# A change to a kernel

A Trainium2 kernel in raw Bass. Each change is traced through the code before it is run; then its result is given, and at the end why.

## The inputs

From the reference program:

~~~python
kernel_name = 'mk_dlrm_tower_d1_rec_r8_524a89'
~~~

The reference program's inputs, by name, type and shape:

~~~text
dense_ctx: float32 [512, 16]
ids: int32 [512, 39]
tbl_0: float32 [1250, 16]
tbl_1: float32 [1250, 16]
tbl_2: float32 [125000, 16]
tbl_3: float32 [1250, 16]
tbl_4: float32 [1250, 16]
tbl_5: float32 [125000, 16]
tbl_6: float32 [125000, 16]
tbl_7: float32 [12500, 16]
tbl_8: float32 [125000, 16]
tbl_9: float32 [1000, 16]
tbl_10: float32 [1000, 16]
tbl_11: float32 [125000, 16]
tbl_12: float32 [1000, 16]
tbl_13: float32 [1250, 16]
tbl_14: float32 [1000, 16]
tbl_15: float32 [12500, 16]
tbl_16: float32 [1250, 16]
tbl_17: float32 [125000, 16]
tbl_18: float32 [1000, 16]
tbl_19: float32 [12500, 16]
tbl_20: float32 [12500, 16]
tbl_21: float32 [12500, 16]
tbl_22: float32 [1000, 16]
tbl_23: float32 [12500, 16]
tbl_24: float32 [12500, 16]
tbl_25: float32 [1000, 16]
tbl_26: float32 [12500, 16]
tbl_27: float32 [1000, 16]
tbl_28: float32 [125000, 16]
tbl_29: float32 [1000, 16]
tbl_30: float32 [1000, 16]
tbl_31: float32 [1250, 16]
tbl_32: float32 [1000, 16]
tbl_33: float32 [1250, 16]
tbl_34: float32 [12500, 16]
tbl_35: float32 [1250, 16]
tbl_36: float32 [1250, 16]
tbl_37: float32 [1000, 16]
tbl_38: float32 [12500, 16]
W_top1: float32 [400, 512]
b_top1: float32 [512]
W_top2: float32 [512, 256]
b_top2: float32 [256]
W_top3: float32 [256, 1]
L0_rec_w0: float32 [1521, 128]
L0_rec_w1: float32 [4992, 128]
L0_rec_w2: float32 [4992, 128]
L0_rec_b0: float32 [128]
L0_rec_b1: float32 [128]
L0_rec_b2: float32 [128]
~~~

## The kernel

This version passes the check below. Parts that the changes do not touch are left out, as marked.

~~~python
import concourse.bass as bass
import numpy as np
from concourse import mybir
from contextlib import ExitStack
FIELDS = 39
EMB = 16
BATCH = 512
UNITS = 128
TOP1, TOP2 = 512, 256
CB = 32
CHUNKS = BATCH // CB
ROWS = CB * EMB
COLS = 128
TILES = ROWS // COLS
GATHERS = 10
SLOT_FIELDS = 128 // CB
LAST_SLOTS = FIELDS * CB - (GATHERS - 1) * 128
OFFSETS = (FIELDS + 1) // 2
PER_TILE = 128 // FIELDS
PAIR_OFFSETS = list(range(2, OFFSETS))
PAIR_TILES = len(PAIR_OFFSETS) // PER_TILE
PAIR_ROWS = PER_TILE * FIELDS
EXTRA = 128 - PAIR_ROWS
EXTRA_PAIRS = [(0, 0, 1, FIELDS - 1), (2, 2 * EXTRA, 2 * EXTRA + 1, 2 * EXTRA - 1)]
SQUARES = PAIR_TILES
PAIR_GROUPS = [[0, 1], [2, 3], [4, 5], [6]]
NP = len(PAIR_GROUPS)
PICKED = 3
SCRATCH_FIELDS = FIELDS + 5 * SLOT_FIELDS
DMA_SCRATCH = 4096
PER_BANK = 4
A_BANKS = 5
BANKS = -(-FIELDS // PER_BANK)
D_BANKS = BANKS - A_BANKS
A_FIELDS = A_BANKS * PER_BANK - 1
D_FIELDS = FIELDS - A_FIELDS
ADDS = A_BANKS - 1
LEFT = (D_FIELDS - 3, D_FIELDS - 2)
TOTAL = (D_FIELDS - 4) % PER_BANK
MERGES = 3
A_RING, D_RING = 2, 3
SUMS = 5
LEAD = 7
PATTERN = ["D", "A"] * 5
JOBS = []
for _it in range(CHUNKS + 1):
    JOBS += [(1, _it, _q) for _q in range(TILES)] if _it < CHUNKS else []
    JOBS += [(2, _it - 1, _q) for _q in range(TILES)] if _it else []
NJ = len(JOBS)
JOB_AT = {j: n for n, j in enumerate(JOBS)}
def step_at(it, q):
    return JOB_AT[(1, it, q) if q < TILES else (2, it - 1, q - TILES)]
FINISHES = [(0, 0, None, None), (0, 1, (0, 3), (0, 16)), (1, 0, (step_at(1, 0), 3), (step_at(1, 1), 0))]
for _it in range(1, CHUNKS + 1):
    if _it >= 2:
        _q = 0 if _it < CHUNKS else TILES
        FINISHES.append((2, _it - 2, (step_at(_it, _q), 3), (step_at(_it, _q + 1), 3)))
    if _it < CHUNKS - 1:
        FINISHES.append((0, _it + 1, (step_at(_it, 3), 0), (step_at(_it, 3), 14)))
    if _it < CHUNKS:
        FINISHES.append((1, _it, (step_at(_it, 4), 3), (step_at(_it, 5), 3 if _it < CHUNKS - 1 else 1)))
FINISHES.append((2, CHUNKS - 1, None, None))
FINISH_NO = {(k, c): f for f, (k, c, _, _) in enumerate(FINISHES)}
NORMS = [([(0, 0)], None, None, None), ([(0, 1)], (1, 1), (1, 0), (1, 4)),
         ([(1, 0)], (step_at(1, 1), 3), (step_at(1, 1), 1), (step_at(1, 1), 9))]
for _it in range(1, CHUNKS + 1):
    if _it < CHUNKS - 1:
        NORMS.append(([(0, _it + 1)], (step_at(_it, 4), 1), (step_at(_it, 4), 0), (step_at(_it, 4), 6)))
    _items = [(1, _it)] if _it < CHUNKS else []
    _items += [(2, _it - 2)] if _it >= 2 else []
    if _it == CHUNKS - 1:
        NORMS.append((_items, (step_at(_it, 5), 4), (step_at(_it, 5), 1), (step_at(_it, 5), 9)))
    elif _it < CHUNKS:
        NORMS.append((_items, (step_at(_it, 7), 7), (step_at(_it, 7), 3), (step_at(_it + 1, 0), 2)))
    else:
        NORMS.append((_items, (step_at(_it, 5), 7), (step_at(_it, 5), 3), (step_at(_it, 6), 2)))
NORMS.append(([(2, CHUNKS - 1)], None, None, None))
HALVES_AT = {}
for _b, (_items, _, _, _at) in enumerate(NORMS):
    for _k, _c in _items:
        if _at and _k < 2:
            if _c == (1 if _k == 0 else 0):
                HALVES_AT[_k + 1, _c] = (1, 3) if _k == 0 else (step_at(1, 1), 4)
            else:
                HALVES_AT[_k + 1, _c] = (step_at(_c - 1, 5), 0) if _k == 0 else \
                    (step_at(_c + 1, 1), 0) if _c < CHUNKS - 1 else (step_at(_c, 5), 3)
NORM_NO = {item: b for b, (items, _, _, _) in enumerate(NORMS) for item in items}
PAIRS_AT, SQUARES_AT, PAIR_MATMULS_AT = {}, {}, {}
for _c in range(1, CHUNKS):
    _it = _c - 1
    if _it == 0:
        _made = []
        _summed = {(0, 0): [0, 1], (0, 2): [2, 3], (0, 4): [4, 5], (0, 6): [6]}
    else:
        _i = [step_at(_it, q) for q in range(3)]
        if _it == 1:
            _made = [(_i[0], 2), (_i[0], 12), (_i[1], 8), (_i[2], 2)]
            _summed = {(_i[0], 5): [0], (_i[0], 8): [1]}
        else:
            _last = step_at(_it - 1, 7)
            _made = [(_last, 4), (_i[0], 12), (_i[1], 8), (_i[2], 2)]
            _summed = {(_last, 8): [0], (_i[0], 2): [1]}
        _summed.update({(_i[0], 9): [2], (_i[1], 4): [3], (_i[1], 9): [4], (_i[2], 2): [5], (_i[2], 8): [6]})
    if _it:
        SQUARES_AT[step_at(_it, 1), 3] = _c
    PAIRS_AT.update({at: (_c, p) for p, at in enumerate(_made)})
    PAIR_MATMULS_AT.update({at: (_c, tiles) for at, tiles in _summed.items()})
SQ = 32
OVER = FIELDS - SQ
TURNS_AT = {((0, 12) if _c == 1 else (step_at(_c - 1, 2), 9)): _c for _c in range(1, CHUNKS)}
W_LOADS = {1: [(0, 16), (16, 28), (28, 39)], 2: [(0, 14), (14, 27), (27, 39)]}
W_PIECES = {1: [(0, 16), (16, 28), (28, 39)], 2: [(0, 7), (7, 14), (14, 21), (21, 27), (27, 33), (33, 39)]}
GATHERS_BEFORE = 7
W2_LOADS_FIRST, W2_FIRST = 1, 2
W2_HIGH_AT = {(1, 1): 2, (1, 2): 3, (2, 1): 4, (2, 2): 5}
W2_LOW_AT = {(1, 14): 2, (2, 10): 3, (3, 10): 4, (4, 8): 5}
CTX_ROWS = 2 * 32 + EMB
CTX_STEP = step_at(5, 0)
TOP_AT = {(NJ - 1, 2): 0, (NJ - 1, 4): 1, (NJ - 1, 6): 2}
FEATURE_AT = [0, BATCH, 2 * BATCH + CB]
def cin_kernel(nc, idx_in, base_in, table, ctx_t, w0a, w0b, w1, w2, b0, b1, b2,
               w_top1, b_top1, w_top2, b_top2, w_top3, out):
    f32, f32r, i32 = mybir.dt.float32, mybir.dt.float32r, mybir.dt.int32
    ALU, ACT, AX = mybir.AluOpType, mybir.ActivationFunctionType, mybir.AxisListType
    F32_MAX = float(np.finfo(np.float32).max)
    scratch = nc.dram_tensor("x_scratch", [CHUNKS, SCRATCH_FIELDS * CB, EMB], f32, kind="Internal").ap()
    with ExitStack() as ctx:
        def sb(name, shape, dt=f32):
            return ctx.enter_context(nc.sbuf_tensor(name, shape, dt))
        def pb(name):
            return ctx.enter_context(nc.psum_tensor(name, [128, 512], f32))
        def sem(name):
            return ctx.enter_context(nc.semaphore(name))
# ... lines 134 to 136 left out
        gathered = sb("gathered", [128, 2, GATHERS, EMB])
        x_pairs = sb("x_pairs", [128, PAIR_TILES + 2, ROWS])
        x_rot = x_pairs[:, 0:PAIR_TILES, :]
        x_reps = [x_pairs[:, PAIR_TILES + i, :] for i in range(2)]
        x_rep = x_reps[0]
        z0 = sb("z0", [128, PAIR_TILES + 1, ROWS])
        w0_sb = sb("w0_sb", [128, PAIR_TILES + 1, UNITS])
        z0s = sb("z0s", [PAIR_ROWS, ROWS], f32r)
        w0s = sb("w0s", [PAIR_ROWS, UNITS], f32r)
        low_rows = sb("low_rows", [128, 2])
        ones = sb("ones", [128, 128])
# ... lines 148 to 166 left out
        turns = scaled[0:FIELDS, 1, 0:PICKED, :]
# ... lines 168 to 182 left out
        bank_a = [pb(f"bank_a{n}") for n in range(A_RING)]
        bank_d = [pb(f"bank_d{n}") for n in range(D_RING)]
        acc0 = pb("acc0")
        turned = pb("turned")
# ... lines 187 to 196 left out
        bias_loaded = sem("bias_loaded")
        w_loaded = {k: [sem(f"w{k}_loaded{part}") for part in range(len(W_LOADS[k]))] for k in (1, 2)}
        w_hi_made = {k: sem(f"w{k}_hi_made") for k in (1, 2)}
        w_lo_made = {k: sem(f"w{k}_lo_made") for k in (1, 2)}
        ones_made = sem("ones_made")
        identity_made = sem("identity_made")
        low_rows_set = sem("low_rows_set")
        w0s_hi_made = sem("w0s_hi_made")
        w0s_made = sem("w0s_made")
        x_squared = sem("x_squared")
        squares_hi_made = sem("squares_hi_made")
        twice_made = sem("twice_made")
        turns_made = sem("turns_made")
        picked = sem("picked")
        pairs_made = sem("pairs_made")
        pairs_summed = sem("pairs_summed")
        x_sq_loaded = sem("x_sq_loaded")
        x_col_made = sem("x_col_made")
        a_ready = sem("a_ready")
        a_scaled = sem("a_scaled")
        a_added = sem("a_added")
        d_ready = sem("d_ready")
        d_added = sem("d_added")
        merged = sem("merged")
        turn_done = sem("turn_done")
        biased = sem("biased")
        squared = sem("squared")
        values_summed = sem("values_summed")
        squares_summed = sem("squares_summed")
        norm_done = sem("norm_done")
        root_done = sem("root_done")
# ... lines 228 to 232 left out
        h_ready = sem("h_ready")
        prev_made = {k: sem(f"prev{k}_made") for k in (1, 2)}
        prev_hi_made = {k: sem(f"prev{k}_hi_made") for k in (1, 2)}
        prev_lo_made = {k: sem(f"prev{k}_lo_made") for k in (1, 2)}
        top_loaded = sem("top_loaded")
        lows_of_made = sem("lows_of_made")
        ctx_cleared = sem("ctx_cleared")
        ctx_hi_made = sem("ctx_hi_made")
        ctx_made = sem("ctx_made")
        top_bias_loaded = sem("top_bias_loaded")
        h1_ps = sem("h1_ps")
        h1_done = sem("h1_done")
        h2_ps = sem("h2_ps")
        h2_done = sem("h2_done")
        y_ps = sem("y_ps")
        y_done = sem("y_done")
        y_stored = sem("y_stored")
        PAIR_LOADS = [2 * PER_TILE + 3, 2 * PER_TILE + 3, PER_TILE, 0]
        NOT_LOADED = [PER_TILE + 2, 1, 0, 0]
        R_STEPS = 4
        TOP_LOADS = 2 * 3 + 2
        def a_fields_of(a):
            return min(PER_BANK, A_FIELDS - a * PER_BANK)
        def d_fields_of(d):
            return min(PER_BANK, D_FIELDS - d * PER_BANK)
        def d_count(n, d):
            return n * D_FIELDS + min(PER_BANK * (d + 1), D_FIELDS)
        def gathered_by(c):
            return 16 * GATHERS * (c // 2 + 1)
        def x_of(c, q, m):
            part, at = (0, m) if m < SQ else (1, m - OVER)
            return x_col[:, c % 3, part, q, at:at + 1]
        def load_rows(queue, c, p, to, first, dims):
            rows = scratch[c, :, :].rearrange("(m b) e -> m (b e)", b=CB)
            at = rows[first:first + 1, :]
            queue.dma_start(to, bass.AP(at.tensor, at.offset, dims + [[1, ROWS]])).then_inc(pairs_loaded[p], 16)
        def load_reps(queue, c, p):
            for kk in range(PER_TILE):
                load_rows(queue, c, p, x_reps[p][kk * FIELDS:(kk + 1) * FIELDS, :], 0, [[ROWS, FIELDS]])
            load_rows(queue, c, p, x_reps[p][PAIR_ROWS:128, :], EXTRA_PAIRS[p][1], [[2 * ROWS, EXTRA]])
        def load_partners(queue, c, p):
            tiles = [i for i in PAIR_GROUPS[p] if c or i >= PICKED]
            if tiles:
                for kk in range(PER_TILE):
                    load_rows(queue, c, p, x_rot[kk * FIELDS:(kk + 1) * FIELDS, tiles[0]:tiles[0] + len(tiles), :],
                              PAIR_OFFSETS[PER_TILE * tiles[0] + kk], [[ROWS, FIELDS], [PER_TILE * ROWS, len(tiles)]])
            if p < 2:
                tile, _, *partners = EXTRA_PAIRS[p]
                for i, partner in enumerate(partners):
                    if tile + i in tiles:
                        load_rows(queue, c, p, x_rot[PAIR_ROWS:128, tile + i, :], partner, [[2 * ROWS, EXTRA]])
        def load_squares(queue, c):
            rows = scratch[c, :, :].rearrange("(m b) e -> m (b e)", b=CB)
            for part in range(2):
                at = rows[part * OVER:part * OVER + 1, :]
                queue.dma_start(x_sq[:, part, :, :],
                                bass.AP(at.tensor, at.offset, [[SQ, COLS // SQ], [ROWS, SQ], [COLS, TILES], [1, SQ]])
                                ).then_inc(x_sq_loaded, 16)
        def squares_landed(c):
            return 16 * 2 * (c + 1)
        def pairs_landed(c, p):
            return 16 * ((c + 1) * PAIR_LOADS[p] - NOT_LOADED[p])
        raws = {1: w1, 2: w2}
        def load_raw(queue, k, part):
            lo, hi = W_LOADS[k][part]
            queue.dma_start(w_raw[k][:, lo:hi, :], raws[k][:, lo:hi, :]).then_inc(w_loaded[k][part], 16)
        def bdim(ap):
            return ap.rearrange("p (b e) -> p b e", e=EMB)
        def feature_columns(items):
            k, c = items[0]
            first = h[:, FEATURE_AT[k] + c * CB:FEATURE_AT[k] + (c + 1) * CB]
            ats = [FEATURE_AT[k] + c * CB for k, c in items]
            steps = {b - a for a, b in zip(ats, ats[1:])} or {CB}
            assert len(steps) == 1
            return bass.AP(first.tensor, first.offset, [first.ap[0], [steps.pop(), len(items)], [1, CB]])
        block = ctx.enter_context(nc.Block())
        @block.gpsimd
        def _(pool):
            def make_rows(c):
                nc.gpsimd.tensor_tensor(out=idx[:, c % 2, :], in0=ids_sb[:, c * GATHERS:(c + 1) * GATHERS],
                                        in1=base_sb[:, :], op=ALU.add).then_inc(idx_made, 1)
            def start_chunk(c):
                if c >= 2:
                    pool.wait_ge(scratch_stored, (c - 1) * 48)
                pool.wait_ge(idx_made, c + 1)
            def gather(c, j):
                n = 128 if j < GATHERS - 1 else LAST_SLOTS
                nc.gpsimd.indirect_dma_start(
                    out=gathered[0:n, c % 2, j, :], out_offset=None, in_=table[:, :],
                    in_offset=bass.IndirectOffsetOnAxis(ap=idx[0:n, c % 2, j:j + 1], axis=0)
                ).then_inc(gather_done[c % 2], 16)
                if j == GATHERS // 2 and 1 <= c < CHUNKS - 1:
                    pool.wait_ge(gather_done[(c - 1) % 2], gathered_by(c - 1))
                    make_rows(c + 1)
            def add_bank(at):
                n, a = divmod(at, A_BANKS)
                if n >= NJ or a == 0:
                    return
                pool.wait_ge(a_scaled, at + 1)
                if a > 1:
                    pool.wait_ge(a_added, ADDS * n + a - 1)
                w = a_fields_of(a)
                nc.gpsimd.tensor_tensor(out=sums[:, n % SUMS, 0:w, :], in0=sums[:, n % SUMS, 0:w, :],
                                        in1=scaled[:, a - 1, 0:w, :], op=ALU.add).then_inc(a_added, 1)
            def low(k, c):
                pool.wait_ge(prev_hi_made[k], c + 1)
                nc.gpsimd.tensor_tensor(out=prev_lo[k][:, c % 2, :], in0=prev[:, k - 1, :],
                                        in1=prev_hi[k][:, c % 2, :].bitcast(f32),
                                        op=ALU.subtract).then_inc(prev_lo_made[k], 1)
# ... lines 342 to 366 left out
            for n in range(NJ):
                k, c, q = JOBS[n]
                it, place = (c, q) if k == 1 else (c + 1, q + TILES)
                per_step = 3 if it == 0 else 2
                first = place * per_step if it + 2 < CHUNKS else GATHERS
                if it == 0:
                    first += GATHERS_BEFORE
                elif it + 2 < CHUNKS and place == 0:
                    start_chunk(it + 2)
                for a in range(A_BANKS):
                    add_bank(A_BANKS * n + LEAD + a)
                    if 1 <= a <= per_step and first + a - 1 < GATHERS:
                        gather(it + 2, first + a - 1)
                    for item, at in HALVES_AT.items():
                        if at == (n, a):
                            low(*item)
        @block.sync
        def _(sp):
            def store_chunk(c):
                g = gathered[:, c % 2, :, :]
                dst = scratch[c, :, :]
                full = (GATHERS - 1) * 128
                sp.wait_ge(gather_done[c % 2], gathered_by(c))
                sp.dma_start(dst[0:full, :].rearrange("(j p) e -> p j e", p=128),
                             g[:, 0:GATHERS - 1, :]).then_inc(scratch_stored, 16)
                sp.dma_start(dst[full:full + LAST_SLOTS, :].rearrange("(j p) e -> p j e", p=LAST_SLOTS),
                             g[0:LAST_SLOTS, GATHERS - 1:GATHERS, :]).then_inc(scratch_stored, 16)
                sp.dma_start(dst[FIELDS * CB:SCRATCH_FIELDS * CB, :].rearrange("(j p) e -> p j e", p=128),
                             g[:, 0:5, :]).then_inc(scratch_stored, 16)
            sp.dma_start(ids_sb[:, :], idx_in).then_inc(ids_loaded, 16)
            sp.dma_start(base_sb[:, :], base_in).then_inc(ids_loaded, 16)
            store_chunk(0)
            for c in range(CHUNKS):
                sp.wait_ge(scratch_stored, (c + 1) * 48)
                if c:
                    sp.wait_ge(pairs_made, c * NP)
                for p in range(NP - 1):
                    if p < 2:
                        load_reps(sp, c, p)
                    if c:
                        load_partners(sp, c, p)
                if c:
                    sp.wait_ge(x_col_made, c)
                load_squares(sp, c)
                if c == 1:
                    for part in range(W2_LOADS_FIRST, len(W_LOADS[2])):
                        load_raw(sp, 2, part)
                if c + 1 < CHUNKS:
                    store_chunk(c + 1)
                if c == 4:
                    sp.wait_ge(w_lo_made[1], len(W_PIECES[1]))
                    sp.wait_ge(w_lo_made[2], len(W_PIECES[2]))
                    sp.wait_ge(ctx_cleared, 1)
                    for row in range(0, CTX_ROWS, 32):
                        sp.dma_start(top1c_raw[row:row + EMB, :],
                                     w_top1[3 * 128:3 * 128 + EMB, :]).then_inc(top_loaded, 16)
                        sp.dma_start(ctx_raw[row:row + EMB, :], ctx_t).then_inc(top_loaded, 16)
                    sp.dma_start(top1_sb, w_top1[0:3 * 128, :].rearrange("(k p) n -> p k n", p=128)
                                 ).then_inc(top_loaded, 16)
                    sp.dma_start(top2_sb, w_top2.rearrange("(k p) n -> p k n", p=128)).then_inc(top_loaded, 16)
            sp.wait_ge(y_done, 1)
            sp.dma_start(out, y_sb[:, :]).then_inc(y_stored, 16)
            sp.wait_ge(y_stored, 16)
        @block.scalar
        def _(act):
            def split_high(k, piece):
                lo, hi = W_PIECES[k][piece]
                part = [first <= lo < last for first, last in W_LOADS[k]].index(True)
                act.wait_ge(w_loaded[k][part], 16)
                nc.scalar.activation(w_hi[k][:, lo:hi, :], w_raw[k][:, lo:hi, :], ACT.Copy).then_inc(w_hi_made[k], 1)
            def scale_bank(at):
# ... lines 438 to 441 left out
                act.wait_ge(a_ready, at + 1)
                if k == 1 and q == 0 and a == 0:
                    act.wait_ge(x_col_made, c + 1)
                if a == 0:
# ... lines 446 to 456 left out
            def square_x(c):
                act.wait_ge(pairs_loaded[0], pairs_landed(c, 0))
                if c:
                    act.wait_ge(pairs_made, c * NP)
                    act.wait_ge(pairs_summed, c)
                nc.scalar.activation(z0[0:PAIR_ROWS, SQUARES, :], x_rep[0:PAIR_ROWS, :],
                                     ACT.Square).then_inc(x_squared, 1)
                act.wait_ge(x_squared, c + 1)
                nc.scalar.activation(z0s[:, :], z0[0:PAIR_ROWS, SQUARES, :], ACT.Copy).then_inc(squares_hi_made, 1)
            def layer_sums(k):
                return acc0 if k == 0 else turned
            def finish_squares(k, c):
                f = FINISH_NO[k, c]
                if k == 0:
                    act.wait_ge(pairs_summed, c + 1)
                else:
                    act.wait_ge(turn_done, JOB_AT[k, c, TILES - 1] + 1)
                if f:
                    act.wait_ge(squares_summed, f)
                nc.scalar.activation(squares[:, :], layer_sums(k)[:, :], ACT.Square,
                                     bias=bias[:, k:k + 1]).then_inc(squared, 1)
            def finish_values(k, c):
                if c:
                    if k < 2:
                        act.wait_ge(prev_made[k + 1], c)
                    else:
                        act.wait_ge(values_summed, FINISH_NO[k, c - 1] + 1)
                nc.scalar.activation(t[:, k, :], layer_sums(k)[:, :], ACT.Identity,
                                     bias=bias[:, k:k + 1]).then_inc(biased, 1)
            def roots(b):
                ks = [k for k, _ in NORMS[b][0]]
                act.wait_ge(norm_done, b + 1)
                act.wait_ge(root_tried, 1)
                if b:
                    act.wait_ge(r_step, b * R_STEPS)
                nc.scalar.activation(root[:, ks[0]:ks[-1] + 1, :],
                                     norm2[:, ks[0] * CB:(ks[-1] + 1) * CB].rearrange("p (k b) -> p k b", b=CB),
                                     ACT.Sqrt).then_inc(root_done, 1)
            def high(k, c):
                act.wait_ge(prev_made[k], c + 1)
                nc.scalar.activation(prev_hi[k][:, c % 2, :], prev[:, k - 1, :],
                                     ACT.Copy).then_inc(prev_hi_made[k], 1)
# ... lines 499 to 515 left out
            act.wait_ge(twice_made, 1)
            def turned_by(first, dims):
                at = twice[:, first:]
                return bass.AP(at.tensor, at.offset, [at.ap[0]] + dims)
            for tile in range(PICKED):
                assert PAIR_OFFSETS[PER_TILE * tile + 2] == PAIR_OFFSETS[PER_TILE * tile] + 2
                nc.scalar.activation(turns[:, tile, 0:PAIR_ROWS].rearrange("p (k m) -> p k m", m=FIELDS),
                                     turned_by(PAIR_OFFSETS[PER_TILE * tile], [[1, PER_TILE], [1, FIELDS]]),
                                     ACT.Copy).then_inc(turns_made, 1)
            for first, _, *partners in EXTRA_PAIRS:
                for i, partner in enumerate(partners):
                    if first + i < PICKED:
                        nc.scalar.activation(turns[:, first + i, PAIR_ROWS:128], turned_by(partner, [[2, EXTRA]]),
                                             ACT.Copy).then_inc(turns_made, 1)
            act.wait_ge(w0_loaded, 32)
            nc.scalar.activation(w0s[:, :], w0_sb[0:PAIR_ROWS, SQUARES, :], ACT.Copy).then_inc(w0s_hi_made, 1)
            for piece in range(len(W_PIECES[1])):
                split_high(1, piece)
# ... lines 534 to 592 left out
        def _(pe):
            def three_terms(bank, k, c, q, m, count):
                at = slice(q * COLS, (q + 1) * COLS)
                lo, hi = prev_lo[k][:, c % 2, at], prev_hi[k][:, c % 2, at]
                to = bank[:, 0:count * UNITS]
                w_h = w_hi[k][:, m:m + count, :].rearrange("p m u -> p (m u)")
                w_l = w_lo[k][:, m:m + count, :].rearrange("p m u -> p (m u)")
                nc.tensor.matmul(to, lo, w_h, start=True, stop=False)
                nc.tensor.matmul(to, hi, w_l, start=False, stop=False)
                return nc.tensor.matmul(to, hi, w_h, start=False, stop=True)
            def bank_for_act(at):
# ... lines 604 to 607 left out
                if n == 0:
                    m = a * PER_BANK
                    pe.wait_ge(w_lo_made[1], 1 + sum(m >= lo for lo, _ in W_PIECES[1][1:]))
                if (k, c, q) == (2, 0, 0) and a == 0:
                    pe.wait_ge(w_lo_made[2], len(W_PIECES[2]))
                if n == 0 and a == 0:
                    pe.wait_ge(prev_first_lo_made, 1)
                elif a == 0 and q == (1 if (k, c) == (1, 0) else 0):
                    pe.wait_ge(prev_lo_made[k], c + 1)
                if at >= A_RING:
                    pe.wait_ge(a_scaled, at - A_RING + 1)
                three_terms(bank_a[at % A_RING], k, c, q, a * PER_BANK, a_fields_of(a)).then_inc(a_ready, 1)
            def bank_for_dve(n, d):
                k, c, q = JOBS[n]
                at = D_BANKS * n + d
                if n == 0:
                    pe.wait_ge(w_lo_made[1], len(W_PIECES[1]))
                if at >= D_RING:
                    was, bank = divmod(at - D_RING, D_BANKS)
                    if bank == D_BANKS - 1:
                        pe.wait_ge(merged, MERGES * (was + 1))
                    else:
                        pe.wait_ge(d_added, d_count(was, bank))
                three_terms(bank_d[at % D_RING], k, c, q, A_FIELDS + d * PER_BANK,
                            d_fields_of(d)).then_inc(d_ready, 1)
            def turn_sums(n):
                k, c, q = JOBS[n]
                pe.wait_ge(merged, MERGES * (n + 1))
                if q == 0 and n >= TILES:
                    k, c, _ = JOBS[n - 1]
                    pe.wait_ge(biased, FINISH_NO[k, c] + 1)
                nc.tensor.transpose(turned[:, q * COLS:(q + 1) * COLS], sums[:, n % SUMS, TOTAL, :],
                                    identity[:, :]).then_inc(turn_done, 1)
            def pair_matmul(c, tile):
                group = [p for p in range(NP) if tile in PAIR_GROUPS[p]][0]
                if tile == 0 and c:
                    pe.wait_ge(biased, FINISH_NO[0, c - 1] + 1)
                if tile == PAIR_GROUPS[group][0]:
                    pe.wait_ge(pairs_made, c * NP + group + 1)
                rows = 128 if tile <= EXTRA_PAIRS[-1][0] + 1 else PAIR_ROWS
                if tile == SQUARES:
                    nc.tensor.matmul(acc0[:, :], w0s[:, :], z0s[:, :], start=False, stop=True).then_inc(pairs_summed, 1)
                else:
                    nc.tensor.matmul(acc0[:, :], w0_sb[0:rows, tile, :], z0[0:rows, tile, :],
                                     start=(tile == 0), stop=False)
            def norms(b):
                items = NORMS[b][0]
                ks = [k for k, _ in items]
                pe.wait_ge(squares_summed, max(FINISH_NO[item] for item in items) + 1)
                if b:
                    pe.wait_ge(h_ready, b)
                nc.tensor.matmul(norm2[:, ks[0] * CB:(ks[-1] + 1) * CB], ones[:, :],
                                 ssq[:, ks[0]:ks[-1] + 1, :].rearrange("p k b -> p (k b)"),
                                 start=True, stop=True).then_inc(norm_done, 1)
            def pick(tile):
                nc.tensor.matmul(bank_d[tile][:, :], turns[:, tile, :], x_rep[0:FIELDS, :],
                                 start=True, stop=True).then_inc(picked, 1)
            def keep_busy(count):
                for _ in range(count):
                    nc.tensor.matmul(turned[:, :], ones[:, :], w_raw[1][:, 0:4, :].rearrange("p m u -> p (m u)"),
                                     start=True, stop=True)
            pe.wait_ge(identity_made, 1)
            pe.wait_ge(w_loaded[1][0], 16)
            pe.wait_ge(gather_done[0], gathered_by(0))
            keep_busy(3)
            pe.wait_ge(scratch_stored, 48)
            keep_busy(4)
            pe.wait_ge(turns_made, 2 * PICKED)
            pe.wait_ge(pairs_loaded[0], pairs_landed(0, 0))
            for tile in range(PICKED):
                pick(tile)
            pe.wait_ge(w0_folded, 1)
            pe.wait_ge(w0s_made, 1)
            for tile in range(PAIR_TILES + 1):
                pair_matmul(0, tile)
            keep_busy(2)
            norms(0)
            keep_busy(2)
            for at in range(LEAD):
                bank_for_act(at)
            N1, N2 = TOP1 // 128, TOP2 // 128
            tops = [acc0, bank_a[0], bank_a[1], bank_d[0]]
            feats = [(top1c_sb, ctx_sb[:, :])] + \
                    [(top1_sb[:, k, :], h[:, FEATURE_AT[k]:FEATURE_AT[k] + BATCH]) for k in range(3)]
            def top1(n, k):
                w, x = feats[k]
                return nc.tensor.matmul(tops[n][:, :], w[:, n * 128:(n + 1) * 128], x, start=(k == 0), stop=(k == 3))
            for n in range(NJ):
                d = a = 0
                for place, whose in enumerate(PATTERN):
                    if whose == "D":
                        bank_for_dve(n, d)
                        d += 1
                    else:
                        bank_for_act(A_BANKS * n + LEAD + a)
                        a += 1
                    if place == 5 and n:
                        turn_sums(n - 1)
                    if (n, place) in TOP_AT:
                        pe.wait_ge(top_loaded, TOP_LOADS * 16)
                        pe.wait_ge(ctx_made, 2)
                        pe.wait_ge(h_ready, len(NORMS) - 2)
                        pe.wait_ge(biased, FINISH_NO[0, CHUNKS - 1] + 1)
                        top1(0, TOP_AT[n, place])
                    if (n, place) in PAIR_MATMULS_AT:
                        c, tiles = PAIR_MATMULS_AT[n, place]
                        for tile in tiles:
                            pair_matmul(c, tile)
                    for b, (_, at, _, _) in enumerate(NORMS):
                        if at == (n, place):
                            norms(b)
# ... lines 719 to 722 left out
            for k in range(3):
                top1(2, k)
            norms(len(NORMS) - 1)
            pe.wait_ge(d_added, NJ * D_FIELDS)
            for k in range(3):
                top1(3, k)
            pe.wait_ge(h_ready, len(NORMS))
            for n in range(N1):
                top1(n, 3).then_inc(h1_ps, 1)
            pe.wait_ge(top_bias_loaded, 3 * 16)
            for k in range(N1):
                pe.wait_ge(h1_done, k + 1)
                for n in range(N2):
                    mm = nc.tensor.matmul(bank_d[1 + n][:, :], top2_sb[:, k, n * 128:(n + 1) * 128], h1[:, k, :],
                                          start=(k == 0), stop=(k == N1 - 1))
                    if k == N1 - 1:
                        mm.then_inc(h2_ps, 1)
            for k in range(N2):
                pe.wait_ge(h2_done, k + 1)
                mm = nc.tensor.matmul(turned[0:1, :], top3_sb[:, k:k + 1], h2[:, k, :],
                                      start=(k == 0), stop=(k == N2 - 1))
            mm.then_inc(y_ps, 1)
        @block.vector
        def _(dve):
            def split_low(k, piece):
                lo, hi = W_PIECES[k][piece]
                dve.wait_ge(w_hi_made[k], piece + 1)
                nc.vector.tensor_tensor(out=w_lo[k][:, lo:hi, :], in0=w_raw[k][:, lo:hi, :],
                                        in1=w_hi[k][:, lo:hi, :].bitcast(f32),
                                        op=ALU.subtract).then_inc(w_lo_made[k], 1)
            def make_pairs(c, p):
                tiles = PAIR_GROUPS[p]
                count = len(tiles)
                if p == NP - 1:
                    dve.wait_ge(squares_hi_made, c + 1)
                    nc.vector.scalar_tensor_tensor(out=z0s[:, :], in0=z0s[:, :].bitcast(f32),
                                                   scalar=low_rows[0:PAIR_ROWS, 0:1], in1=z0[0:PAIR_ROWS, SQUARES, :],
                                                   op0=ALU.mult, op1=ALU.add).then_inc(pairs_made, 1)
                    return
                dve.wait_ge(pairs_loaded[p], pairs_landed(c, p))
                if c and p == 0:
                    dve.wait_ge(pairs_summed, c)
                rows = 128 if p < 2 else PAIR_ROWS
                if c == 0 and p < 2:
                    for i in tiles:
                        if i < PICKED:
                            dve.wait_ge(picked, i + 1)
                        mult = nc.vector.tensor_tensor(out=z0[:, i, :], in0=bank_d[i][:, :] if i < PICKED else x_rot[:, i, :],
                                                       in1=x_reps[p][:, :], op=ALU.mult)
                    mult.then_inc(pairs_made, 1)
                    return
                nc.vector.tensor_tensor(out=z0[0:rows, tiles[0]:tiles[0] + count, :],
                                        in0=x_reps[min(p, 1)][0:rows, :].unsqueeze(1).to_broadcast([rows, count, ROWS]),
                                        in1=x_rot[0:rows, tiles[0]:tiles[0] + count, :],
                                        op=ALU.mult).then_inc(pairs_made, 1)
            def turn_x(c):
                dve.wait_ge(x_sq_loaded, squares_landed(c))
                if c >= 3:
                    dve.wait_ge(a_scaled, A_BANKS * (JOB_AT[2, c - 3, TILES - 1] + 1))
                nc.vector.transpose(x_col[:, c % 3, :, :, :].rearrange("p k q m -> p (k q m)"),
                                    x_sq[:, :, :, :].rearrange("p k q m -> p (k q m)")).then_inc(x_col_made, 1)
            def taken(n, u):
                d, i = divmod(u, PER_BANK)
                return bank_d[(D_BANKS * n + d) % D_RING][:, i * UNITS:(i + 1) * UNITS]
            def add_field(n, u):
                k, c, q = JOBS[n]
                d, i = divmod(u, PER_BANK)
                if i == 0:
                    dve.wait_ge(d_ready, D_BANKS * n + d + 1)
                if u == 0 and k == 1 and q == 0:
                    dve.wait_ge(x_col_made, c + 1)
                if u < PER_BANK:
                    dve.wait_ge(a_added, ADDS * (n + 1))
                elif u < D_FIELDS - 1:
                    dve.wait_ge(d_added, n * D_FIELDS + u + 1 - PER_BANK)
                else:
                    dve.wait_ge(merged, MERGES * n + 1)
                total = sums[:, n % SUMS, TOTAL if u == D_FIELDS - 1 else u % PER_BANK, :]
                nc.vector.scalar_tensor_tensor(
                    out=taken(n, u) if u in LEFT else total, in0=taken(n, u), scalar=x_of(c, q, A_FIELDS + u),
                    in1=total, op0=ALU.mult, op1=ALU.add).then_inc(d_added, 1)
            def merge(n, step):
                first, second = LEFT
                total = sums[:, n % SUMS, TOTAL, :]
                other = sums[:, n % SUMS, (D_FIELDS - 1) % PER_BANK, :]
                if step == 0:
                    dve.wait_ge(d_added, n * D_FIELDS + first + 1)
                    out, in0, in1 = total, taken(n, first), total
                elif step == 1:
                    dve.wait_ge(d_added, n * D_FIELDS + second + 1)
                    out, in0, in1 = taken(n, second), taken(n, second), other
                else:
                    dve.wait_ge(d_added, (n + 1) * D_FIELDS)
                    dve.wait_ge(merged, MERGES * n + 2)
                    out, in0, in1 = total, taken(n, second), total
                nc.vector.tensor_tensor(out=out, in0=in0, in1=in1, op=ALU.add).then_inc(merged, 1)
            def sum_values(k, c):
                dve.wait_ge(biased, FINISH_NO[k, c] + 1)
                nc.vector.tensor_reduce(dsum[:, k, :], bdim(t[:, k, :]), AX.X, ALU.add).then_inc(values_summed, 1)
            def sum_squares(k, c):
                dve.wait_ge(squared, FINISH_NO[k, c] + 1)
                nc.vector.tensor_reduce(ssq[:, k, :], bdim(squares[:, :]), AX.X, ALU.add).then_inc(squares_summed, 1)
            def span_of(b):
                ks = [k for k, _ in NORMS[b][0]]
                return slice(ks[0], ks[-1] + 1)
            def reciprocal_step(b, step):
                s = span_of(b)
                if step == 0:
                    dve.wait_ge(root_done, b + 1)
                    nc.vector.reciprocal(r_first[:, s, :], root[:, s, :]).then_inc(r_step, 1)
                    return
                dve.wait_ge(r_step, b * R_STEPS + step)
                if step == 1:
                    sq = norm2[:, s.start * CB:s.stop * CB].rearrange("p (k b) -> p k b", b=CB)
                    nc.vector.scalar_tensor_tensor(out=r[:, s, :], in0=sq, scalar=F32_MAX, in1=r_first[:, s, :],
                                                   op0=ALU.min, op1=ALU.mult).then_inc(r_step, 1)
                if step == 2:
                    nc.vector.scalar_tensor_tensor(out=r[:, s, :], in0=r[:, s, :], scalar=-0.5, in1=r_first[:, s, :],
                                                   op0=ALU.mult, op1=ALU.mult).then_inc(r_step, 1)
                if step == 3:
                    nc.vector.scalar_tensor_tensor(out=r[:, s, :], in0=r[:, s, :], scalar=1.5, in1=r_first[:, s, :],
                                                   op0=ALU.add, op1=ALU.mult).then_inc(r_step, 1)
            def features(b):
                s = span_of(b)
                dve.wait_ge(r_step, (b + 1) * R_STEPS)
                dve.wait_ge(values_summed, max(FINISH_NO[item] for item in NORMS[b][0]) + 1)
                nc.vector.tensor_tensor(out=feature_columns(NORMS[b][0]), in0=r[:, s, :], in1=dsum[:, s, :],
                                        op=ALU.mult).then_inc(h_ready, 1)
            def make_prev(b, k, c):
                dve.wait_ge(r_step, (b + 1) * R_STEPS)
                if c:
                    dve.wait_ge(prev_lo_made[k], c)
                if c >= 2:
                    dve.wait_ge(d_ready, D_BANKS * (JOB_AT[k, c - 2, TILES - 1] + 1))
                nc.vector.tensor_tensor(out=bdim(prev[:, k - 1, :]), in0=bdim(t[:, k - 1, :]),
                                        in1=r[:, k - 1, :].unsqueeze(2).to_broadcast([128, CB, EMB]),
                                        op=ALU.mult).then_inc(prev_made[k], 1)
            nc.vector.memset(lows_of[:, :], 0.0).then_inc(lows_of_made, 1)
            dve.wait_ge(lows_of_made, 1)
            nc.vector.memset(lows_of[64:96, 0:1], -1.0).then_inc(lows_of_made, 1)
            nc.vector.memset(lows_of[32:64, 1:2], -1.0).then_inc(lows_of_made, 1)
            dve.wait_ge(w0_loaded, 32)
            nc.vector.tensor_tensor(out=w0_sb[:, 0:PAIR_TILES, :], in0=w0_sb[:, 0:PAIR_TILES, :],
# ... lines 866 to 882 left out
            def first_prev(columns, made):
                examples = slice(columns.start // EMB, columns.stop // EMB)
                count = examples.stop - examples.start
                nc.vector.tensor_tensor(out=bdim(prev[:, 0, columns]), in0=bdim(t[:, 0, columns]),
                                        in1=r[:, 0, examples].unsqueeze(2).to_broadcast([128, count, EMB]),
                                        op=ALU.mult).then_inc(made, 1)
            def first_low(columns, made):
                nc.vector.tensor_tensor(out=prev_lo[1][:, 0, columns], in0=prev[:, 0, columns],
                                        in1=prev_hi[1][:, 0, columns].bitcast(f32),
                                        op=ALU.subtract).then_inc(made, 1)
# ... lines 893 to 904 left out
            def clear_ctx():
                dve.wait_ge(w_lo_made[1], len(W_PIECES[1]))
                nc.vector.memset(w_raw[1][0:96, 12:20, :], 0.0).then_inc(ctx_cleared, 1)
            def split_ctx(at):
                dve.wait_ge(ctx_hi_made, at + 1)
                dve.wait_ge(lows_of_made, 3)
                out, raw = ((ctx_sb, ctx_raw), (top1c_sb, top1c_raw))[at]
                nc.vector.scalar_tensor_tensor(out=out[:, :], in0=out[:, :].bitcast(f32),
                                               scalar=lows_of[0:CTX_ROWS, at:at + 1], in1=raw,
                                               op0=ALU.mult, op1=ALU.add).then_inc(ctx_made, 1)
            for n in range(NJ):
                for u in range(D_FIELDS):
# ... lines 917 to 953 left out
def kernel(**inputs):
    import concourse.bacc as bacc
    from concourse.bass_utils import run_bass_kernel_spmd
    def lay(a):
        return np.ascontiguousarray(a)
# ... lines 959 to 961 left out
    def slots(a):
        a = a.reshape(CHUNKS, CB, FIELDS).transpose(0, 2, 1)
        a = np.concatenate([a, np.zeros((CHUNKS, slot_fields - FIELDS, CB), a.dtype)], axis=1)
        a = a.reshape(CHUNKS, GATHERS, SLOT_FIELDS * CB)
        return lay(a.transpose(2, 0, 1).reshape(128, CHUNKS * GATHERS))
# ... lines 967 to 975 left out
        for n, partner in enumerate(partners):
# ... lines 977 to 986 left out
    def units_first(w):
        return lay(w.reshape(FIELDS, UNITS, UNITS).transpose(1, 0, 2))
# ... lines 989 to 1007 left out
    args = [nc.dram_tensor(f"in_{name}", a.shape, mybir.dt.from_np(a.dtype), kind="ExternalInput").ap()
            for name, a in arrays.items()]
    args.append(nc.dram_tensor("scores", (1, BATCH), mybir.dt.float32, kind="ExternalOutput").ap())
# ... lines 1011 to 1014 left out
~~~

## The check

Each version is built for the chip and then run in the instruction-level simulator with its race detector on. The run must end, and the outputs must be finite and agree with the reference within bounds. A version can fail by a data race, a semaphore race, a deadlock, NaN or inf, wrong values, a read of memory that it has not written, or a refusal by the build. The simulator fills memory that was never written with NaN and refuses most reads of bytes that still belong to an earlier tile.

## Change 1, to the kernel above

~~~diff
--- before.py
+++ after.py
@@ -21,10 +21,11 @@
 PAIR_TILES = len(PAIR_OFFSETS) // PER_TILE
 PAIR_ROWS = PER_TILE * FIELDS
 EXTRA = 128 - PAIR_ROWS
-EXTRA_PAIRS = [(0, 0, 1, FIELDS - 1), (2, 2 * EXTRA, 2 * EXTRA + 1, 2 * EXTRA - 1)]
+EXTRA_PAIRS = [(0, 0, 1, FIELDS - 1), (3, 2 * EXTRA, 2 * EXTRA + 1, 2 * EXTRA - 1)]
 SQUARES = PAIR_TILES
-PAIR_GROUPS = [[0, 1], [2, 3], [4, 5], [6]]
+PAIR_GROUPS = [[0, 1, 2], [3, 4, 5], [6]]
 NP = len(PAIR_GROUPS)
+WITH_EXTRA = [first + n for first, _, *partners in EXTRA_PAIRS for n in range(len(partners))]
 PICKED = 3
 SCRATCH_FIELDS = FIELDS + 5 * SLOT_FIELDS
 DMA_SCRATCH = 4096
@@ -54,7 +55,7 @@
 for _it in range(1, CHUNKS + 1):
     if _it >= 2:
         _q = 0 if _it < CHUNKS else TILES
-        FINISHES.append((2, _it - 2, (step_at(_it, _q), 3), (step_at(_it, _q + 1), 3)))
+        FINISHES.append((2, _it - 2, (step_at(_it, _q), 3), (step_at(_it, _q + 1), 12 if _it < CHUNKS - 1 else 3)))
     if _it < CHUNKS - 1:
         FINISHES.append((0, _it + 1, (step_at(_it, 3), 0), (step_at(_it, 3), 14)))
     if _it < CHUNKS:
@@ -94,13 +95,13 @@
     else:
         _i = [step_at(_it, q) for q in range(3)]
         if _it == 1:
-            _made = [(_i[0], 2), (_i[0], 12), (_i[1], 8), (_i[2], 2)]
-            _summed = {(_i[0], 5): [0], (_i[0], 8): [1]}
+            _made = [(_i[0], 2), (_i[1], 4), (_i[2], 2)]
+            _summed = {(_i[0], 5): [0], (_i[0], 7): [1], (_i[0], 9): [2]}
         else:
             _last = step_at(_it - 1, 7)
-            _made = [(_last, 4), (_i[0], 12), (_i[1], 8), (_i[2], 2)]
-            _summed = {(_last, 8): [0], (_i[0], 2): [1]}
-        _summed.update({(_i[0], 9): [2], (_i[1], 4): [3], (_i[1], 9): [4], (_i[2], 2): [5], (_i[2], 8): [6]})
+            _made = [(_last, 4), (_i[1], 4), (_i[2], 2)]
+            _summed = {(_last, 7): [0], (_last, 9): [1], (_i[0], 1): [2]}
+        _summed.update({(_i[1], 7): [3], (_i[1], 9): [4], (_i[2], 1): [5], (_i[2], 8): [6]})
     if _it:
         SQUARES_AT[step_at(_it, 1), 3] = _c
     PAIRS_AT.update({at: (_c, p) for p, at in enumerate(_made)})
@@ -209,6 +210,7 @@
         turns_made = sem("turns_made")
         picked = sem("picked")
         pairs_made = sem("pairs_made")
+        first_pairs_made = sem("first_pairs_made")
         pairs_summed = sem("pairs_summed")
         x_sq_loaded = sem("x_sq_loaded")
         x_col_made = sem("x_col_made")
@@ -247,8 +249,9 @@
         y_ps = sem("y_ps")
         y_done = sem("y_done")
         y_stored = sem("y_stored")
-        PAIR_LOADS = [2 * PER_TILE + 3, 2 * PER_TILE + 3, PER_TILE, 0]
-        NOT_LOADED = [PER_TILE + 2, 1, 0, 0]
+        PAIR_LOADS = [2 * PER_TILE + 4, 2 * PER_TILE + 4, 0]
+        NOT_LOADED = [PER_TILE + 3, 0, 0]
+        FIRST_SINGLY = [i for tiles in PAIR_GROUPS for i in tiles[:-1]]
         R_STEPS = 4
         TOP_LOADS = 2 * 3 + 2
         def a_fields_of(a):
@@ -276,11 +279,10 @@
                 for kk in range(PER_TILE):
                     load_rows(queue, c, p, x_rot[kk * FIELDS:(kk + 1) * FIELDS, tiles[0]:tiles[0] + len(tiles), :],
                               PAIR_OFFSETS[PER_TILE * tiles[0] + kk], [[ROWS, FIELDS], [PER_TILE * ROWS, len(tiles)]])
-            if p < 2:
-                tile, _, *partners = EXTRA_PAIRS[p]
-                for i, partner in enumerate(partners):
-                    if tile + i in tiles:
-                        load_rows(queue, c, p, x_rot[PAIR_ROWS:128, tile + i, :], partner, [[2 * ROWS, EXTRA]])
+            tile, _, *partners = EXTRA_PAIRS[p]
+            for i, partner in enumerate(partners + partners[:1]):
+                if tile + i in tiles:
+                    load_rows(queue, c, p, x_rot[PAIR_ROWS:128, tile + i, :], partner, [[2 * ROWS, EXTRA]])
         def load_squares(queue, c):
             rows = scratch[c, :, :].rearrange("(m b) e -> m (b e)", b=CB)
             for part in range(2):
@@ -401,8 +403,7 @@
                 if c:
                     sp.wait_ge(pairs_made, c * NP)
                 for p in range(NP - 1):
-                    if p < 2:
-                        load_reps(sp, c, p)
+                    load_reps(sp, c, p)
                     if c:
                         load_partners(sp, c, p)
                 if c:
@@ -642,9 +643,11 @@
                 group = [p for p in range(NP) if tile in PAIR_GROUPS[p]][0]
                 if tile == 0 and c:
                     pe.wait_ge(biased, FINISH_NO[0, c - 1] + 1)
-                if tile == PAIR_GROUPS[group][0]:
+                if c == 0 and tile in FIRST_SINGLY:
+                    pe.wait_ge(first_pairs_made, FIRST_SINGLY.index(tile) + 1)
+                elif c == 0 or tile == PAIR_GROUPS[group][0]:
                     pe.wait_ge(pairs_made, c * NP + group + 1)
-                rows = 128 if tile <= EXTRA_PAIRS[-1][0] + 1 else PAIR_ROWS
+                rows = 128 if tile in WITH_EXTRA else PAIR_ROWS
                 if tile == SQUARES:
                     nc.tensor.matmul(acc0[:, :], w0s[:, :], z0s[:, :], start=False, stop=True).then_inc(pairs_summed, 1)
                 else:
@@ -762,18 +765,19 @@
                 dve.wait_ge(pairs_loaded[p], pairs_landed(c, p))
                 if c and p == 0:
                     dve.wait_ge(pairs_summed, c)
-                rows = 128 if p < 2 else PAIR_ROWS
-                if c == 0 and p < 2:
+                if c == 0:
                     for i in tiles:
                         if i < PICKED:
                             dve.wait_ge(picked, i + 1)
-                        mult = nc.vector.tensor_tensor(out=z0[:, i, :], in0=bank_d[i][:, :] if i < PICKED else x_rot[:, i, :],
-                                                       in1=x_reps[p][:, :], op=ALU.mult)
-                    mult.then_inc(pairs_made, 1)
+                        rows = 128 if i in WITH_EXTRA else PAIR_ROWS
+                        mult = nc.vector.tensor_tensor(out=z0[0:rows, i, :],
+                                                       in0=bank_d[i][0:rows, :] if i < PICKED else x_rot[0:rows, i, :],
+                                                       in1=x_reps[p][0:rows, :], op=ALU.mult)
+                        mult.then_inc(first_pairs_made if i in FIRST_SINGLY else pairs_made, 1)
                     return
-                nc.vector.tensor_tensor(out=z0[0:rows, tiles[0]:tiles[0] + count, :],
-                                        in0=x_reps[min(p, 1)][0:rows, :].unsqueeze(1).to_broadcast([rows, count, ROWS]),
-                                        in1=x_rot[0:rows, tiles[0]:tiles[0] + count, :],
+                nc.vector.tensor_tensor(out=z0[:, tiles[0]:tiles[0] + count, :],
+                                        in0=x_reps[p].unsqueeze(1).to_broadcast([128, count, ROWS]),
+                                        in1=x_rot[:, tiles[0]:tiles[0] + count, :],
                                         op=ALU.mult).then_inc(pairs_made, 1)
             def turn_x(c):
                 dve.wait_ge(x_sq_loaded, squares_landed(c))
~~~

### Trace

1. Hunks in order.
- Constants: the second `EXTRA_PAIRS` entry starts at tile 3 instead of 2. `PAIR_GROUPS` becomes [0,1,2],[3,4,5],[6], so `NP` goes from 4 to 3. `WITH_EXTRA` is new.
- `FINISHES`: the second place for kind 2 is 12 instead of 3 for middle chunks.
- `_made` and `_summed`: three pair products per chunk instead of four, with matmul places moved.
- New semaphore `first_pairs_made`.
- `PAIR_LOADS`, `NOT_LOADED`, and new `FIRST_SINGLY`.
- `load_partners`: the `p < 2` guard goes, and a third extra-row load is added into `x_rot[117:128, ...]`.
- SP loop: the `p < 2` guard on `load_reps` goes.
- `pair_matmul`: new waits, and rows by `WITH_EXTRA`.
- `make_pairs`: chunk 0 is done tile by tile with `first_pairs_made`. Later chunks multiply all 128 rows with `x_reps[p]`.

2. Constants by hand. `PER_TILE` = 128 // 39 = 3, `PAIR_ROWS` = 117, `EXTRA` = 11, `OFFSETS` = 20, `PAIR_OFFSETS` = 2..19, `PAIR_TILES` = 6, `SQUARES` = 6, `PICKED` = 3. `EXTRA_PAIRS` = [(0, 0, 1, 38), (3, 22, 23, 21)]. `WITH_EXTRA` = [0, 1, 3, 4]. `FIRST_SINGLY` = [0, 1, 3, 4], since the last group [6] gives nothing.

3. Do the load counts match? For c >= 1 and p = 0, `load_reps` issues 3 + 1 = 4, the `kk` loop issues 3, and the extra loop over `partners + partners[:1]` issues 3 (tiles 0, 1, 2). That is 10 = 2*3+4. For p = 1, tiles 3, 4, 5 also give 10. For c = 0 and p = 0, `tiles` is empty because all are below `PICKED`, so 6 are missing, which equals `PER_TILE + 3`. For c = 0 and p = 1, tiles 3, 4, 5 are all at or above 3, so nothing is missing, matching 0. The chunk-0 call of `load_partners` is in lines left out. The printed counts agree.

4. Does a 128-row product for c >= 1 read unwritten rows? It reads `x_rot[:, 0:3, :]` and `x_rot[:, 3:6, :]`. Rows 117:128 of tiles 2 and 5 now come from the third extra load, `load_rows(queue, c, p, x_rot[PAIR_ROWS:128, tile + i, :], ...)` with i = 2, counted in `pairs_landed`. Their products lie in z0 rows that the matmul skips, since `rows` is 117 for tiles 2 and 5. Those bytes are written before they are read.

5. Do `pairs_made` and `first_pairs_made` meet their waits? In chunk 0, DVE increments first (tile 0), first (1), pairs (2), first (3), first (4), pairs (5), then pairs for the squares. PE waits first >= 1, first >= 2, pairs >= 1, first >= 3, first >= 4, pairs >= 2, pairs >= 3. For chunk c >= 1 the three increments reach 3c+1, 3c+2 and 3c+3, and PE waits for these at tiles 0, 3 and 6. The counters fit, provided DVE starts chunk 0.

6. What must chunk 0 have first? `make_pairs(0, 0)` runs `dve.wait_ge(picked, i + 1)` for i = 0, 1, 2. `picked` is incremented by `pick(tile)` on PE. Before that, PE executes `pe.wait_ge(turns_made, 2 * PICKED)`, which is `turns_made >= 6`. Is this still reachable after the second `EXTRA_PAIRS` entry moved?

7. Increments of `turns_made` on ACT. The first loop, `for tile in range(PICKED)`, gives 3. The second loop is `for first, _, *partners in EXTRA_PAIRS`, guarded by `if first + i < PICKED`.
- Before the change: entry (0, ...) gives tiles 0 and 1, so 2 increments. Entry (2, ...) gives tile 2 (i = 0), so 1, while i = 1 gives 3 and is refused. The total is 3 + 2 + 1 = 6, exactly what PE waited for.
- After the change: entry (0, ...) gives 2. Entry (3, ...) gives 3 < 3 false and 4 < 3 false, so 0. The total is 3 + 2 = 5.

8. Could another increment supply the sixth? No printed line outside these two loops touches `turns_made`. The passing version's printed increments already sum to exactly 6. No hunk alters these loops or adds an increment, so any unseen increments cannot have changed with the diff unless they depend on the altered constants. The printed lines leave the semaphore at 5 against a wait for 6.

9. Consequence on the queues. PE stops at `turns_made >= 6`, before any `pick`. `picked` stays 0, so DVE stops in `make_pairs(0, 0)` at `picked >= 1`. `pairs_made` and `pairs_summed` stay 0. SP stops in its c = 1 trip at `pairs_made >= NP`. No score is produced.

10. A second fault lies behind the wait. `turns[:, 2, 117:128]` was written only by the old i = 0 copy of entry (2, ...). `pick(2)` still takes `turns[:, tile, :]`, all 128 columns. Those 11 columns would be unwritten, or hold whatever `scaled` last had there. DVE reads only `bank_d[2][0:117, :]`, but the matmul's own operand read would remain. The blocked wait comes first, so that read is never reached.

11. Remaining places. z0 reuse: `make_pairs(c, 0)` waits `pairs_summed >= c`, and the p = 1 product follows it in DVE order, so PE is finished with the old tiles. Reuse of `x_rot` and `x_reps` by SP: `pairs_made >= 3c` needs all three increments of the previous chunk, and the last comes after both products. `square_x` reads `x_rep` after `pairs_loaded[0]`, and the squares' `pairs_made` follows it through `squares_hi_made`. Operands stay legal: `bank_d[i][0:rows, :]` is one PSUM input beside one SBUF input, both starting at partition 0.

12. Weighing. The missing `turns_made` increment holds on every schedule and is met in the prologue, before any matmul of chunk 0's pairs. The partly written `turns` comes later and is hidden by it. The forecast is a deadlock: PE waits for 6 on a semaphore that ends at 5.

Verdict before the run: it deadlocks (chance of passing: 3 in 100).

### Result

The version deadlocked.

~~~text
DeadlockException: Deadlock detected!
simulate(): machine quiescent with 20 timeline(s) still parked — deadlock:
  core 0 I-12681: parked on SemWait { wait: SyncWait { sync_type: semaphore, id: 130, ant_name: Some("picked"), wait_mode: sem_ge_imm, wait_value: Some(1), wait_reg: None }, receive_overhead_ns: 7 }
  core 0 I-155: parked on SemWait { wait: SyncWait { sync_type: semaphore, id: 137, ant_name: Some("a_scaled"), wait_mode: sem_ge_imm, wait_value: Some(2), wait_reg: None }, receive_overhead_ns: 35 }
  core 0 I-2098: parked on SemWait { wait: SyncWait { sync_type: semaphore, id: 131, ant_name: Some("pairs_made"), wait_mode: sem_ge_imm, wait_value: Some(3), wait_reg: None }, receive_overhead_ns: 0 }
[cut]
~~~

## Trying a fix

Steps 7 and 9 found it: the DVE stands at `picked` 1 and SP at `pairs_made` 3 because `turns_made` ends at 5. Copying tile 2's spare columns from `partners[:1]`, as `load_partners` does, supplies the sixth increment and mends step 10.

~~~diff
--- before.py
+++ after.py
@@ -525,5 +525,5 @@
                                      ACT.Copy).then_inc(turns_made, 1)
             for first, _, *partners in EXTRA_PAIRS:
-                for i, partner in enumerate(partners):
+                for i, partner in enumerate(partners + partners[:1]):
                     if first + i < PICKED:
                         nc.scalar.activation(turns[:, first + i, PAIR_ROWS:128], turned_by(partner, [[2, EXTRA]]),
~~~

Entry 0 now fills tiles 0, 1 and 2, while entry 3 still fills none, so 3 + 3 = 6 meets the unchanged wait and `pick(2)` reads only written columns. The extra rows of `bank_d[2]` are never used. Running past the prologue exposes the moved places, such as 12 in `FINISHES`, whose ACT and DVE loops are left out; a second deadlock there is the main risk, though a modest one. Chance of passing: 88 in 100.

The patched version passed the check.

The run confirms that six increments free the prologue and that the moved places which the forecast feared raise no error in the simulator; the patched version was not run on a chip. The patch cures the fault and the unfilled columns behind it, and keeps every line of the change. It adds one ACT copy, into 11 columns whose products the printed code does not use.

## Why change 1 failed

A wait for at least a count can end only if the increments that the code issues reach that count. Before the change the fixed `2 * PICKED` matched the table: three of its four extra tiles lay below `PICKED`, as many as the first loop's copies, and the change leaves two.

A chip would hang too: the Trainium skill's page on debugging hangs lists unsatisfiable semaphore waits as a cause.

The trace in hindsight. The forecast was right, and by the true cause. Steps 7 and 9 decided it and hold. Step 3 rested partly on the left-out chunk-0 call of `load_partners`, and step 8 on there being no increment of `turns_made` in the lines left out, since even one that the change leaves alone would have been the sixth; the result and the repair fit both. Step 10's second fault, the unfilled columns 117 to 127 of `turns` for tile 2, was never reached in the failing run. The patched version does not have it, since the added copy fills those columns.

To carry over. When a change alters a constant or a table that decides how many increments a loop issues, recount those increments against every wait on that semaphore, above all where the wait is written as a separate product such as `2 * PICKED`. Also check which columns the dropped copy used to fill and who still reads them.
